# A change to a kernel

A Trainium2 kernel in raw Bass. Each change is traced through the code before it is run; then its result is given, and at the end why.

## The inputs

From the reference program:

~~~python
kernel_name = 'mk_adaln_ffn_d1_seqx_r4_e0216b'
_drawn_inputs = setup_inputs
def setup_inputs(seed: int=0):
    np.random.seed(seed)
    _w = jnp.asarray
    def _rec_inputs():
        import jax
        import jax.numpy as jnp
        _rk = jax.random.key(seed)
        x = -7.109e-05 + 0.9999 * jax.random.normal(jax.random.fold_in(_rk, 1), (64, 64, 512), jnp.float32)
        _lenS = 64 - jax.random.randint(jax.random.fold_in(_rk, 7), (64,), 0, max(1, 64 // 4) + 1, jnp.int32)
        _lenS2 = 64 - jax.random.randint(jax.random.fold_in(_rk, 8), (64,), 0, max(1, 64 // 4) + 1, jnp.int32)
        itok_B_1_198 = jax.random.randint(jax.random.fold_in(_rk, 11), (64,), 1, 199, jnp.int32)
        return (x, itok_B_1_198)
    x, itok_B_1_198 = _rec_inputs()
    def _L0_cond_setup():
        import jax, jax.numpy as jnp
        import numpy as np
        B, C, T = (128, 64, 512)
        S, D = (200, 64)
        key = jax.random.key(seed)
        k1, k2, k3 = jax.random.split(key, 3)
        x = jax.random.normal(k1, (B, C, T), dtype=jnp.float32)
        conditions = jax.random.randint(k2, (B,), 0, S, dtype=jnp.int64)
        weights = jax.random.normal(k3, (S, C, D), dtype=jnp.float32) / jnp.sqrt(jnp.float32(C))
        return {'x': x, 'conditions': conditions, 'weights': weights}
    _L0_cond_all = _L0_cond_setup()
    _L0_cond_in = {k: v for k, v in _L0_cond_all.items() if k in ('weights',)}
    del _L0_cond_all
    def _L0_ffn_setup():
        import jax, jax.numpy as jnp
        import numpy as np
        B, T, D = (1, 256, 512)
        F_DIM = 352
        E = 8
        TOPK = 2
        key = jax.random.key(seed)
        ks = jax.random.split(key, 5)
        x = jax.random.normal(ks[0], (B, T, D), dtype=jnp.float32)
        gate_w = jax.random.normal(ks[1], (E, D), dtype=jnp.float32) * 0.02
        gate_proj = jax.random.normal(ks[2], (E, F_DIM, D), dtype=jnp.float32) * 0.02
        up_proj = jax.random.normal(ks[3], (E, F_DIM, D), dtype=jnp.float32) * 0.02
        down_proj = jax.random.normal(ks[4], (E, D, F_DIM), dtype=jnp.float32) * 0.02
        return {'x': x, 'gate_w': gate_w, 'gate_proj': gate_proj, 'up_proj': up_proj, 'down_proj': down_proj}
    _L0_ffn_all = _L0_ffn_setup()
    _L0_ffn_in = {k: v for k, v in _L0_ffn_all.items() if k in ('gate_w', 'gate_proj', 'up_proj', 'down_proj')}
    del _L0_ffn_all
    return {'x': x, 'itok_B_1_198': itok_B_1_198, 'L0_cond_weights': _L0_cond_in['weights'], 'L0_ffn_gate_w': _L0_ffn_in['gate_w'], 'L0_ffn_gate_proj': _L0_ffn_in['gate_proj'], 'L0_ffn_up_proj': _L0_ffn_in['up_proj'], 'L0_ffn_down_proj': _L0_ffn_in['down_proj']}
def setup_inputs(seed=0):
    import zlib
    import numpy as np
    out = dict(_drawn_inputs(seed))
    spreads = {}
    factors = {}
    for name, (base, spread) in spreads.items():
        noise = np.random.default_rng([zlib.crc32(name.encode()), seed]).standard_normal(out[name].shape)
        drawn = base * np.exp(spread * noise) if base else spread * noise
        out[name] = jnp.asarray(drawn.astype(out[name].dtype))
    for name, factor in factors.items():
        out[name] = (out[name] * factor).astype(out[name].dtype)
    return out
~~~

## The kernel

This version passes the check below. Parts that the changes do not touch are left out, as marked.

~~~python
from contextlib import ExitStack
import concourse.bass as bass
from concourse import mybir
P = 128
ALU = mybir.AluOpType
ACT = mybir.ActivationFunctionType
AX = mybir.AxisListType
F32 = mybir.dt.float32
BF16 = mybir.dt.bfloat16
F16 = mybir.dt.float16
I32 = mybir.dt.int32
TOPK = 2
GROUP = 4
XSLOTS = 4
BIG = 1.0e30
PRODUCTS = ((0, 0), (0, 1), (1, 0))
MANT = float(1 << 23)
N2_MIN = 67 * MANT
S_EXP = 205 * MANT
INV_EXP = 49 * MANT
# ... lines 21 to 27 stand in the diff
    KD = T // P
    NT = N // P
    NG = NT // GROUP
    FC = -(-F // P)
    FR = F - (FC - 1) * P
    TILES = TOPK * NT + E - 1
    META = T
    GU, DN = KD * 2 * F, FC * T
    ROW = T + 16
    assert 2 * C == P and KD * P == T and NG == E == 8 and FC == 3 and (TILES - 3) % XSLOTS == 0
    x2s = nc.dram_tensor("x2s", [N + P, ROW], F32, kind="Internal")
    with ExitStack() as ctx:
        def sb(name, shape, dt=F32):
            return ctx.enter_context(nc.sbuf_tensor(name, shape, dt))
        def sem(name):
            return ctx.enter_context(nc.semaphore(name))
        bank = [ctx.enter_context(nc.psum_tensor(f"bank{i}", [P, 512], F32)) for i in range(8)]
        before = sb("before", [P, P], BF16)
# ... lines 46 to 50 left out
        rev_e = sb("rev_e", [P, NT, E])
# ... lines 52 to 55 left out
        tile_m = sb("tile_m", [P, TOPK, NT])
        idx_lane = sb("idx_lane", [P, 1])
        cond_f = sb("cond_f", [P, NT])
        cond_i = sb("cond_i", [P, NT], I32)
# ... lines 60 to 66 stand in the diff
        QW = TILES + 1
        A1 = max(NT * P, W)
        A2 = A1 + (HN * P + 3 * HN * QW) // 2
# ... lines 70 to 81 stand in the diff
        s_x = sb("s_x", [P, GROUP], I32)
        n2_w = sb("n2_w", [P, 2])
        k_w = sb("k_w", [P, 2], I32)
        s_w = [sb(f"s_w{s}", [P, 2], I32) for s in range(2)]
        inv_w = sb("inv_w", [P, 2, E], I32)
        inv_t = sb("inv_t", [P, 2, TILES + 1])
        lg, lg2, eq, cand = [arena[:, A2 + i * NT * E:A2 + (i + 1) * NT * E].rearrange("p (n e) -> p n e", e=E)
                             for i in range(4)]
        top = sb("top", [P, TOPK, NT])
        first = sb("first", [P, NT])
        gap = sb("gap", [P, NT])
        gap_e = sb("gap_e", [P, NT])
        den = sb("den", [P, NT])
        tw = sb("tw", [P, TOPK, NT])
        tw_all = sb("tw_all", [P, NT, E])
        hot = [sb(f"hot{k}", [P, NT, E]) for k in range(TOPK)]
        member = sb("member", [P, E, NT], BF16)
# ... lines 99 to 139 left out
        n2_h = [sb(f"n2_h{s}", [P, 1]) for s in range(2)]
        k_h = sb("k_h", [P, 1], I32)
        s_h = [sb(f"s_h{s}", [P, 1], I32) for s in range(2)]
        inv_h = [sb(f"inv_h{s}", [P, 1], I32) for s in range(2)]
# ... lines 144 to 154 stand in the diff
        ps_hT = bank[7][:, :].bitcast(F16)
        ps_n2 = bank[6][:, 0:2]
        consts = sem("consts")
        gw_in = sem("gw_in")
        cond_in = sem("cond_in")
        idx_ready = sem("idx_ready")
# ... lines 161 to 173 stand in the diff
        n2_ps = sem("n2_ps")
        w_scale = sem("w_scale")
        w_hi = sem("w_hi")
        w_lo = sem("w_lo")
# ... lines 178 to 184 stand in the diff
        x2_lo = sem("x2_lo")
        lg_ps = sem("lg_ps")
        gap_done = sem("gap_done")
# ... lines 188 to 195 stand in the diff
        hot_done = sem("hot_done")
        list_ps = sem("list_ps")
        list_done = sem("list_done")
# ... lines 199 to 215 left out
        sc_done = sem("sc_done")
        k_step = sem("k_step")
        inv_done = sem("inv_done")
# ... lines 219 to 259 stand in the diff
        @block.gpsimd
        def _(pool):
            dmas = pool.alloc_register("dmas")
# ... lines 263 to 265 left out
            pool.memset(ident_h[:, :], 0.0).then_inc(zeroed, 1)
            pool.memset(before[:, :], 1.0).then_inc(zeroed, 1)
            pool.memset(ones[:, :], 1.0).then_inc(consts, 1)
            pool.iota(lane[:, :], [[0, 1]], base=0, channel_multiplier=1,
                      allow_small_or_imprecise_dtypes=True).then_inc(consts, 1)
            pool.iota(lane_pad[:, :], [[0, 1]], base=N, channel_multiplier=1,
                      allow_small_or_imprecise_dtypes=True).then_inc(consts, 1)
            pool.iota(rev_e[:, :, :], [[0, NT], [-1, E]], base=E, channel_multiplier=0,
                      allow_small_or_imprecise_dtypes=True).then_inc(consts, 1)
            pool.iota(iota_e[:, :], [[1, E]], base=0, channel_multiplier=0,
                      allow_small_or_imprecise_dtypes=True).then_inc(consts, 1)
            pool.iota(iota_r[:, :], [[1, P]], base=0, channel_multiplier=0,
                      allow_small_or_imprecise_dtypes=True).then_inc(consts, 1)
            pool.iota(iota_q[:, :], [[1, QW]], base=0, channel_multiplier=0,
                      allow_small_or_imprecise_dtypes=True).then_inc(consts, 1)
            pool.iota(iota_j[:, :], [[1, QW]], base=0, channel_multiplier=0,
# ... lines 282 to 291 stand in the diff
                               pattern=[[1, P]], channel_multiplier=-1).then_inc(consts, 1)
            pool.wait_ge(idx_ready, 2)
            def pick(g, s, n):
                wait(pool, pick_ld[s], n * 16 * GROUP)
                wait(pool, diag_done, g - 1)
                pool.tensor_copy(pick_idx[s][:, :], cond_i[:, bass.ds(g * GROUP, GROUP)]).then_inc(idx_copied, 1)
# ... lines 298 to 309 left out
            for half in range(2 * TOPK):
                pool.wait_ge(eq_done, half + 1)
                wait(pool, list_ps, half * 2 * HN)
                for val, ent in ((val_t, ent_t), (val_p, ent_v)):
                    ins = pool.tensor_tensor(val, hot_q, ent[:, half * HN:(half + 1) * HN].unsqueeze(2)
                                             .to_broadcast([P, HN, QW]), ALU.mult)
                ins.then_inc(hot_done, 1)
            pool.wait_ge(list_done, 1)
            pool.wait_ge(pads_out, 32)
            for s in range(2):
                pool.wait_ge(rows_st[s], 16 * NG // 2)
            def gather(j, u, copies):
                pool.tensor_copy(g_idx[u][:, :], list_i[:, bass.ds(j, 1)]).then_inc(pool_idx, 1)
                pool.wait_ge(pool_idx, copies)
# ... lines 324 to 327 left out
            def scatter(j, s, copies):
# ... lines 329 to 333 left out
                pool.indirect_dma_start(
                    out=out[:, :], out_offset=bass.IndirectOffsetOnAxis(ap=s_idx[:, :], axis=0),
                    in_=y[s], in_offset=None, compute_op=ALU.add).then_inc(y_st, 16)
# ... lines 337 to 360 left out
        def _(act):
            with nc.allow_non_contiguous_dma(reason="ids of every other batch entry"):
                for b in range(2):
                    act.dma_start(cond_i[b * C:(b + 1) * C, :], cond[b:b + 1, :].to_broadcast([C, NT])).then_inc(cond_in, 16)
            def squares(e, s, n, stage, dump):
                act.wait_ge(w_ld[s], (n + 1) * 16)
# ... lines 367 to 372 stand in the diff
            def stage_of(e):
                return w_res[:, bass.ds((e + 1) * W, GU)], w_res[:, bass.ds((e + 1) * W + GU, DN)]
            def place_of(e):
                return w_res[:, bass.ds(e * W, GU)], w_res[:, bass.ds(e * W + GU, DN)]
            def high(e, s, stage):
                act.wait_ge(w_scale, e + 1)
                wait(act, w_lo, e)
                for m in range(2):
# ... lines 381 to 435 stand in the diff
            def evac_x(j, s):
                act.wait_ge(xT_ps, j + 1)
                act.activation(xgT[s], ps_xT, ACT.Copy).then_inc(xT_done, 1)
            def evac_h(j, s):
                act.wait_ge(hT_ps, j + 1)
                full = 2 * (FC - 1) * P
                act.activation(hT[s][:, 0:full], ps_hT[:, 0:full], ACT.Copy).then_inc(hT_done, 1)
                act.activation(hT[s][0:FR, full:full + 2 * P], ps_hT[0:FR, full:full + 2 * P],
                               ACT.Copy).then_inc(hT_done, 1)
            def hidden(j, s):
# ... lines 446 to 448 left out
                act.activation(sg[s], ps_g[s][:, 0:F], ACT.Silu, scale=sc_gu[s][:, 0:1]).then_inc(sg_done, 1)
                act.wait_ge(h_done, j + 1)
                act.activation(sq, h[s], ACT.Square, accum_out=n2_h[s][:, 0:1]).then_inc(h_sq, 1)
                act.wait_ge(h_scale, j + 1)
                act.activation(h_half[s][:, 0, :], h[s], ACT.Copy,
                               scale=s_h[s][:, 0:1].bitcast(F32)).then_inc(h_hi, 1)
# ... lines 455 to 474 left out
        def _(pe):
            pe.wait_ge(gw_in, 16)
            def sum_lanes(e):
# ... lines 478 to 522 stand in the diff
            def list_half(half):
                pe.wait_ge(hot_done, half + 1)
                for t in range(HN):
                    for v, val in enumerate((val_p, val_t)):
# ... lines 527 to 538 stand in the diff
            pe.wait_ge(list_done, 1)
            def transpose_x(j, u, n):
                pe.wait_ge(xg_ld[u % XSLOTS], 16 * (n + 1))
                wait(pe, xT_done, j)
                halves = xg[u % XSLOTS][:, 0:T].bitcast(F16)
                for v in range(2):
                    for c in range(KD):
                        tr = pe.transpose(ps_xT[:, v, c, :], halves[:, v * T + c * P:v * T + (c + 1) * P], ident_h[:, :])
                tr.then_inc(xT_ps, 1)
            def gate_up(j, s, at, chunks):
# ... lines 549 to 551 left out
                for c in chunks:
                    for n, (vx, vw) in enumerate(PRODUCTS):
                        for b, ps in ((0, ps_g), (1, ps_u)):
                            mm = pe.matmul(ps[s][:, 0:F], xgT[s][:, vx, c, :],
                                           w_16[:, bass.ds(at + vw * W + (2 * c + b) * F, F)],
                                           start=(c == 0 and n == 0), stop=(c == KD - 1 and n == len(PRODUCTS) - 1))
                if KD - 1 in chunks:
                    mm.then_inc(gu_ps, 1)
            def transpose_h(j, s):
# ... lines 561 to 563 left out
                for c in range(FC):
                    w = P if c < FC - 1 else FR
                    for v in range(2):
                        tr = pe.transpose(ps_hT[0:w, (2 * c + v) * P:(2 * c + v + 1) * P],
                                          h_half[s][:, v, c * P:c * P + w], ident_h[:, :])
                tr.then_inc(hT_ps, 1)
            def down(j, s, at):
                pe.wait_ge(hT_done, 2 * (j + 1))
                wait(pe, y_done, j - 1)
                for c in range(FC):
                    w = P if c < FC - 1 else FR
                    for n, (vh, vw) in enumerate(PRODUCTS):
                        mm = pe.matmul(ps_y[s][:, :], hT[s][0:w, (2 * c + vh) * P:(2 * c + vh + 1) * P],
# ... lines 577 to 581 left out
            def step(j, u, n_next, last=False):
                s = u % 2
                at = weights_of(j)
# ... lines 585 to 595 left out
            pe.wait_ge(w_lo, E)
# ... lines 597 to 606 left out
        def _(dve):
            done = [0]
            def link(ins, base=0):
                done[0] += 1
                ins.then_inc(rt, 1)
                dve.wait_ge(rt, base + done[0])
            link(dve.memset(zero_row, 0.0))
            dve.memset(ones_f[:, :], 1.0).then_inc(zeroed, 1)
            dve.wait_ge(cond_in, 32)
            dve.wait_ge(consts, POOL_CONSTS)
            link(dve.tensor_copy(cond_f[:, :], cond_i[:, :]))
            link(dve.tensor_scalar(idx_lane[:, :], lane[:, :], float(C), -float(C), ALU.is_ge, ALU.mult))
            link(dve.tensor_tensor(idx_lane[:, :], idx_lane[:, :], lane[:, :], ALU.add))
            dve.tensor_scalar(cond_i[:, :], cond_f[:, :], float(C), idx_lane[:, 0:1], ALU.mult,
                              ALU.add).then_inc(idx_ready, 2)
# ... lines 622 to 641 stand in the diff
                dve.sem_inc(w_scale, 1)
            def low(e, s, stage, parts=(0, 1)):
                dve.wait_ge(w_hi, e + 1)
                for m in parts:
                    lo, w = ((0, GU), (GU, DN))[m]
                    at = e * (2 * W) + lo
                    ins = dve.scalar_tensor_tensor(out=w_16[:, bass.ds(at + W, w)], in0=stage[m],
                                                   scalar=s_w[s][:, m:m + 1].bitcast(F32), in1=w_16[:, bass.ds(at, w)],
                                                   op0=ALU.mult, op1=ALU.subtract)
                if 1 in parts:
# ... lines 652 to 662 stand in the diff
                    c = slice(b * C, (b + 1) * C)
# ... lines 664 to 722 stand in the diff
            link(dve.tensor_tensor(slots, cum, tot, ALU.subtract))
            link(dve.tensor_tensor(slots, ps_rank, slots, ALU.add))
            ends = cum.rearrange("p (e n) -> p e n", e=E)[:, :, NT - 1]
# ... lines 726 to 750 left out
            def one_hot(half):
                wait(dve, hot_done, half)
                wait(dve, list_ps, half * 2 * HN)
                for out_m, iota, ent, w in ((hot_q, iota_q, ent_q, QW), (hot_r, iota_r, ent_r, P)):
                    eq_ins = dve.tensor_tensor(out_m, iota[:, :].unsqueeze(1).to_broadcast([P, HN, w]),
                                               ent[:, half * HN:(half + 1) * HN].unsqueeze(2)
# ... lines 757 to 764 stand in the diff
            link(dve.tensor_scalar(exp_f[:, :], exp_f[:, :], float(E - 1), None, ALU.min))
# ... lines 766 to 784 stand in the diff
                                          in1=list_f[:, :], op0=ALU.mult, op1=ALU.add))
            link(dve.tensor_copy(list_i[:, :], list_f[:, :]))
            dve.sem_inc(list_done, 1)
            scale_w(E - 2, 0)
            low(E - 2, 0, stage_of(E - 2))
# ... lines 790 to 795 left out
            def weight(j, u, n):
# ... lines 797 to 799 left out
                dve.tensor_tensor(tmp_e[:, :], xg[u][:, META:META + E],
                                  exp_hot[:, bass.ds(j, 1), :].rearrange("p a e -> p (a e)"), ALU.mult).then_inc(tw_step, 1)
                wait(dve, h_done, j - 1)
                wait(dve, sg_done, j - 1)
                dve.tensor_tensor(sc_gu[u % 2][:, :], xg[u][:, META + E:META + E + 1],
                                  inv_t[:, 0, bass.ds(j, 1)], ALU.mult).then_inc(sc_done, 1)
                dve.wait_ge(tw_step, j + 1)
                dve.tensor_reduce(tw_t[u][:, :], tmp_e[:, :], AX.X, ALU.add).then_inc(tw_done, 1)
            def hidden(j, u):
# ... lines 809 to 813 left out
                dve.scalar_tensor_tensor(out=h[s], in0=ps_u[s][:, 0:F], scalar=sc_gu[s][:, 0:1], in1=sg[s],
                                         op0=ALU.mult, op1=ALU.mult).then_inc(h_done, 1)
# ... lines 816 to 832 left out
                dve.scalar_tensor_tensor(out=h_half[s][:, 1, :], in0=h[s], scalar=s_h[s][:, 0:1].bitcast(F32),
                                         in1=h_half[s][:, 0, :], op0=ALU.mult, op1=ALU.subtract).then_inc(h_lo, 1)
            def scaled(j, u):
# ... lines 836 to 839 left out
                dve.tensor_scalar(y[s], ps_y[s][:, :], sc_y[s][:, 0:1], None, ALU.mult).then_inc(y_done, 1)
# ... lines 841 to 851 left out
def kernel(x, itok_B_1_198, L0_cond_weights, L0_ffn_gate_w, L0_ffn_gate_proj, L0_ffn_up_proj, L0_ffn_down_proj):
# ... lines 853 to 855 left out
    B, C, T = x.shape
    E, F, _ = L0_ffn_gate_proj.shape
    N = B * C
    flat = np.ascontiguousarray(x).reshape(N, T)
    def chunked(w):
        return np.transpose(np.asarray(w).reshape(E, F, T // 128, 128), (0, 3, 2, 1))
    gate_up = np.stack([chunked(L0_ffn_gate_proj), chunked(L0_ffn_up_proj)], axis=3).reshape(E, 128, -1)
    FC = -(-F // 128)
    down = np.zeros((E, FC * 128, T), dtype=np.asarray(L0_ffn_down_proj).dtype)
    down[:, 0:F] = np.transpose(np.asarray(L0_ffn_down_proj), (0, 2, 1))
# ... lines 866 to 871 stand in the diff
        "weights": np.concatenate([gate_up, down], axis=2),
    }
    nc = bacc.Bacc("TRN2", target_bir_lowering=False, num_devices=1)
# ... lines 875 to 880 left out
~~~

## The check

Each version is built for the chip and then run in the instruction-level simulator with its race detector on. The run must end, and the outputs must be finite and agree with the reference within bounds. A version can fail by a data race, a semaphore race, a deadlock, NaN or inf, wrong values, a read of memory that it has not written, or a refusal by the build. The simulator fills memory that was never written with NaN and refuses most reads of bytes that still belong to an earlier tile.

## Change 1, to the kernel above

~~~diff
--- before.py
+++ after.py
@@ -21,7 +21,7 @@
 def wait(eng, sem, count):
     if not isinstance(count, int) or count > 0:
         eng.wait_ge(sem, count)
-def adaln_moe(nc, x, cond, cond_w, gate_w, weights, F, out):
+def adaln_moe(nc, x, xT, cond, cond_w, gate_w, weights, F, out):
     N, T = x.shape
     C = cond_w.shape[1]
     E, W = weights.shape[0], weights.shape[2]
@@ -60,7 +60,6 @@
         spare = sb("spare", [P, FC * P + F])
         zero_row = spare[:, 0:ROW]
         gw_sb = sb("gw_sb", [P, KD, E])
-        ident_f = sb("ident_f", [P, P])
         w_res = sb("w_res", [P, E * W])
         w_16 = w_res[:, :].bitcast(F16)
         HN = NT // 2
@@ -70,12 +69,17 @@
         A3 = A2 + 4 * NT * E
         arena = sb("arena", [P, max(A3 + 3 * NT * E, A1 + GROUP * P + W, A1 + 8 * T + QW * E)])
         w_last = arena[:, 0:W]
-        X0 = E * W - NT * T
+        XT_SLOTS = 4
+        X0 = E * W - XT_SLOTS * GROUP * T
+        def x_slot(g):
+            return (g, 1) if g < 2 else (2 + g % 2, g // 2)
         w_pick = [arena[:, A1 + s * GROUP * C:A1 + (s + 1) * GROUP * C].rearrange("p (g c) -> p g c", c=C)
                   for s in range(2)]
         w_dump = arena[:, A1 + GROUP * P:A1 + GROUP * P + W]
         rows = [sb(f"rows{s}", [P, GROUP, ROW]) for s in range(2)]
         pick_idx = [sb(f"pick_idx{s}", [P, GROUP], I32) for s in range(2)]
+        xT_in = [rows[s][:, :, :].rearrange("p g t -> p (g t)")[:, 0:KD * GROUP * P]
+                 .rearrange("p (c n) -> p c n", c=KD) for s in range(2)]
         xg_sb = sb("xg_sb", [P, NT, E])
         n2_x = sb("n2_x", [P, GROUP])
         k_x = sb("k_x", [P, GROUP], I32)
@@ -144,11 +148,12 @@
         sc_y = [sb(f"sc_y{s}", [P, 1]) for s in range(2)]
         tw_t = [sb(f"tw_t{s}", [P, 1]) for s in range(XSLOTS)]
         y = [rows[1][:, s, 0:T] for s in range(2)]
-        ps_t = ps_x2 = bank[0:4]
-        ps_xg = bank[4][:, 0:NT * E].rearrange("p (n e) -> p n e", e=E)
-        ps_lg = bank[5][:, 0:NT * E].rearrange("p (n e) -> p n e", e=E)
+        X_BANKS = 6
+        ps_x2 = bank[0:X_BANKS]
+        ps_xg = [bank[s][:, 0:GROUP * E].rearrange("p (n e) -> p n e", e=E) for s in range(2)]
+        ps_lg = [bank[4 + s][:, 0:NT // 2 * E].rearrange("p (n e) -> p n e", e=E) for s in range(2)]
         ps_rank, ps_tot = bank[7][:, 0:E * NT], bank[7][:, E * NT:2 * E * NT]
-        ps_list = bank[5][:, 0:2 * QW]
+        ps_list = bank[7][:, 0:2 * QW]
         ps_g, ps_u = bank[0:2], bank[2:4]
         ps_y = bank[4:6]
         ps_xT = bank[6][:, :].bitcast(F16).rearrange("p (v c n) -> p v c n", v=2, c=KD)
@@ -161,13 +166,10 @@
         idx_copied = sem("idx_copied")
         zeroed = sem("zeroed")
         pads_out = sem("pads_out")
-        x_ld = [sem(f"x_ld{s}") for s in range(2)]
+        xT_ld = [sem(f"xT_ld{s}") for s in range(2)]
+        x_ld = [sem(f"x_ld{s}") for s in range(XT_SLOTS)]
         pick_ld = [sem(f"pick_ld{s}") for s in range(2)]
         rows_st = [sem(f"rows_st{s}") for s in range(2)]
-        t_ps = sem("t_ps")
-        t_act = sem("t_act")
-        t_dve = sem("t_dve")
-        xg_mm = sem("xg_mm")
         x_st = sem("x_st")
         w_ld = [sem(f"w_ld{s}") for s in range(2)]
         w_sq = sem("w_sq")
@@ -178,7 +180,7 @@
         x_sq = sem("x_sq")
         x_scale = sem("x_scale")
         diag_done = sem("diag_done")
-        diag_zero = sem("diag_zero")
+        xg_ps = sem("xg_ps")
         xg_done = sem("xg_done")
         x2_ps = sem("x2_ps")
         x2_hi = sem("x2_hi")
@@ -188,8 +190,6 @@
         gap_exp = sem("gap_exp")
         routed = sem("routed")
         meta_done = sem("meta_done")
-        x_steps = sem("x_steps")
-        w_steps = sem("w_steps")
         rt = sem("rt")
         ranks_ps = sem("ranks_ps")
         eq_done = sem("eq_done")
@@ -219,41 +219,64 @@
         scy_done = sem("scy_done")
         y_done = sem("y_done")
         y_st = sem("y_st")
-        POOL_CONSTS = 12
+        POOL_CONSTS = 11
         block = ctx.enter_context(nc.Block())
         @block.sync
         def _(sp):
             sp.dma_start(gw_sb[:, :, :], gate_w).then_inc(gw_in, 16)
-            def load(g, s, n):
-                wait(sp, t_ps, (g - 1) * GROUP)
-                sp.dma_start(w_res[:, bass.ds(X0 + g * GROUP * T, GROUP * T)].rearrange("p (i t) -> p i t", t=T),
-                             x[bass.ds(g * GROUP * P, GROUP * P), :].rearrange("(i p) t -> p i t", p=P))\
-                    .then_inc(x_ld[s], 16)
-            def load_w(e, s, stage):
+            def load_xT(g):
+                wait(sp, xg_ps, g - 1)
+                sp.dma_start(xT_in[g % 2], xT[:, g * GROUP * P:(g + 1) * GROUP * P]
+                             .rearrange("(c p) n -> p c n", p=P)).then_inc(xT_ld[g % 2], 16)
+            def load_x(g):
+                slot, _ = x_slot(g)
+                if g >= XT_SLOTS:
+                    sp.wait_ge(x2_ps, (g - 1) * GROUP)
+                at = X0 + slot * GROUP * T
+                sp.dma_start(w_res[:, at:at + GROUP * T].rearrange("p (i t) -> p i t", t=T),
+                             x[g * GROUP * P:(g + 1) * GROUP * P, :].rearrange("(i p) t -> p i t", p=P))\
+                    .then_inc(x_ld[slot], 16)
+            def load_w(e):
+                stage = w_res[:, (e + 1) * W:(e + 2) * W] if e < E - 1 else w_last
                 wait(sp, w_sq, e - 1)
-                sp.dma_start(stage, weights[bass.ds(e, 1)].rearrange("e p w -> p (e w)")).then_inc(w_ld[s], 16)
-            def store(g, s, n):
+                sp.dma_start(stage, weights[e]).then_inc(w_ld[e % 2], 16)
+            def store(g):
+                s = g % 2
                 sp.wait_ge(x2_hi, (g + 1) * GROUP)
                 sp.wait_ge(x2_lo, (g + 1) * GROUP)
                 sp.wait_ge(meta_done, g + 1)
                 sp.dma_start(x2s[bass.ds(g * GROUP * P, GROUP * P), :]
                              .rearrange("(i p) t -> p i t", p=P), rows[s][:, :, :]).then_inc(rows_st[s], 16)
-            for n in range(4):
-                for s in range(2):
-                    load(2 * n + s, s, n)
-                if n < 3:
-                    load_w(n, n % 2, w_res[:, (n + 1) * W:(n + 2) * W])
-            def turn(n, s):
-                sp.wait_ge(x2_ps, (2 * n + 2) * GROUP)
-                load_w(n + 3, s, w_res[:, bass.ds((n + 4) * W, W)])
-                if isinstance(n, int) and n == NG // 2 - 1:
-                    load_w(E - 1, 1, w_last)
-                for i in range(2):
-                    store(2 * n + i, i, n)
-                sp.dma_start(out[bass.ds(n * (N // 4), N // 4), :], x[bass.ds(n * (N // 4), N // 4), :])\
+            def residual(i):
+                sp.dma_start(out[i * (N // 4):(i + 1) * (N // 4), :], x[i * (N // 4):(i + 1) * (N // 4), :])\
                     .then_inc(x_st, 16)
-            for n in range(4):
-                turn(n, (n + 3) % 2)
+            load_xT(0)
+            for g in range(1, NG):
+                load_xT(g)
+                if g < 6:
+                    load_w(g - 1)
+            for g in range(XT_SLOTS):
+                load_x(g)
+            load_x(4)
+            load_w(5)
+            store(0)
+            load_x(5)
+            store(1)
+            load_x(6)
+            store(2)
+            residual(0)
+            load_x(7)
+            store(3)
+            residual(1)
+            store(4)
+            residual(2)
+            store(5)
+            sp.wait_ge(x2_ps, NT)
+            load_w(6)
+            load_w(7)
+            store(6)
+            store(7)
+            residual(3)
             sp.wait_ge(zeroed, 1)
             sp.dma_start(x2s[N:N + P, :], zero_row).then_inc(pads_out, 16)
             sp.dma_start(out[N:N + P, :], zero_row[:, 0:T]).then_inc(pads_out, 16)
@@ -282,10 +305,7 @@
                       allow_small_or_imprecise_dtypes=True).then_inc(consts, 1)
             pool.iota(tile_m[:, :, :], [[0, TOPK], [1, NT]], base=-NT, channel_multiplier=0,
                       allow_small_or_imprecise_dtypes=True).then_inc(consts, 1)
-            pool.memset(ident_f[:, :], 0.0).then_inc(zeroed, 1)
-            pool.wait_ge(zeroed, 4)
-            pool.affine_select(out=ident_f[:, :], in_=ident_f[:, :], compare_op=ALU.not_equal, fill=1.0, base=0,
-                               pattern=[[-1, P]], channel_multiplier=1).then_inc(consts, 1)
+            pool.wait_ge(zeroed, 3)
             pool.affine_select(out=ident_h[:, :], in_=ident_h[:, :], compare_op=ALU.not_equal, fill=1.0, base=0,
                                pattern=[[-1, P]], channel_multiplier=1).then_inc(consts, 1)
             pool.affine_select(out=before[:, :], in_=before[:, :], compare_op=ALU.is_ge, fill=0.0, base=-1,
@@ -367,6 +387,10 @@
                 wait(act, w_scale, e)
                 act.activation(dump[0], stage[0], ACT.Square, accum_out=n2_w[:, 0:1])
                 act.activation(dump[1], stage[1], ACT.Square, accum_out=n2_w[:, 1:2]).then_inc(w_sq, 1)
+            def exp(half):
+                act.wait_ge(gap_done, half + 1)
+                part = slice(half * HN, (half + 1) * HN)
+                act.activation(gap_e[:, part], gap[:, part], ACT.Exp).then_inc(gap_exp, 1)
             def planes(e, v):
                 at = e * (2 * W) + v * W
                 return w_16[:, bass.ds(at, GU)], w_16[:, bass.ds(at + GU, DN)]
@@ -381,55 +405,45 @@
                     hi = act.activation(planes(e, 0)[m], stage[m], ACT.Copy, scale=s_w[s][:, m:m + 1].bitcast(F32))
                 hi.then_inc(w_hi, 1)
             dump = w_dump[:, 0:GU], w_dump[:, GU:W]
-            def copies(g, s):
-                for i in range(0, GROUP, 2):
-                    act.wait_ge(t_ps, g * GROUP + i + 1)
-                    wait(act, xg_mm, (g - 2) * GROUP + i + 1)
-                    act.activation(rows[s][:, i, 0:T], ps_t[i][:, :], ACT.Copy).then_inc(t_act, 1)
-            def transposed(n, s):
-                copies(2 * n, 0)
-                if not isinstance(n, int) or n > 0:
-                    squares(n - 1, s, (n - 1 - s) // 2 if isinstance(n, int) else 0, stage_of(n - 1), dump)
-                copies(2 * n + 1, 1)
-                if not isinstance(n, int) or n > 0:
-                    high(n - 1, s, stage_of(n - 1))
-            for n in range(4):
-                transposed(n, (n + 1) % 2)
-            act.wait_ge(xg_mm, NT)
-            act.activation(xg_sb[:, :, :], ps_xg, ACT.Copy).then_inc(xg_done, 1)
-            def row_squares(g, s, n):
+            for g in range(NG):
+                act.wait_ge(xg_ps, g + 1)
+                act.activation(xg_sb[:, g * GROUP:(g + 1) * GROUP, :], ps_xg[g % 2], ACT.Copy).then_inc(xg_done, 1)
+                if 3 <= g:
+                    high(g - 3, (g - 3) % 2, stage_of(g - 3))
+                if g == 6:
+                    exp(0)
+                if 2 <= g < 7:
+                    squares(g - 2, g % 2, (g - 2) // 2, stage_of(g - 2), dump)
+            def row_squares(g):
+                s = g % 2
                 wait(act, x_scale, g)
-                wait(act, rows_st[s], n * 16)
+                wait(act, rows_st[s], g // 2 * 16)
+                if g < 2:
+                    act.wait_ge(xg_ps, NG)
                 for i in range(GROUP):
-                    act.wait_ge(x2_ps, g * GROUP + i + 1)
-                    act.activation(rows[s][:, i, 0:T], ps_x2[i][:, :], ACT.Square,
+                    t = g * GROUP + i
+                    act.wait_ge(x2_ps, t + 1)
+                    act.activation(rows[s][:, i, 0:T], ps_x2[t % X_BANKS][:, :], ACT.Square,
                                    accum_out=n2_x[:, i:i + 1]).then_inc(x_sq, 1)
-            def row_high(g, s):
+            def row_high(g):
                 act.wait_ge(x_scale, g + 1)
                 for i in range(GROUP):
-                    act.activation(rows[s][:, i, 0:T // 2].bitcast(F16), ps_x2[i][:, :], ACT.Copy,
-                                   scale=s_x[:, i:i + 1].bitcast(F32)).then_inc(x2_hi, 1)
-            def conditioned(n, s):
-                row_squares(2 * n, 0, n)
-                if isinstance(n, int) and n == 0:
-                    act.wait_ge(gap_done, 1)
-                    act.activation(gap_e[:, :], gap[:, :], ACT.Exp).then_inc(gap_exp, 1)
-                row_high(2 * n, 0)
-                if not isinstance(n, int) or n > 0:
-                    e = n + 2
-                    wait(act, w_lo, e)
-                    squares(e, s, (e - s) // 2, stage_of(e), place_of(e))
-                row_squares(2 * n + 1, 1, n)
-                row_high(2 * n + 1, 1)
-                if not isinstance(n, int) or n > 0:
-                    high(e, s, stage_of(e))
-            for n in range(4):
-                conditioned(n, n % 2)
+                    act.activation(rows[g % 2][:, i, 0:T // 2].bitcast(F16), ps_x2[(g * GROUP + i) % X_BANKS][:, :],
+                                   ACT.Copy, scale=s_x[:, i:i + 1].bitcast(F32)).then_inc(x2_hi, 1)
+            for g in range(NG):
+                row_squares(g)
+                if g == 0:
+                    exp(1)
+                row_high(g)
+                if g == 4:
+                    act.wait_ge(w_lo, 5)
+                    squares(5, 1, 2, stage_of(5), place_of(5))
+                if g == 5:
+                    high(5, 1, stage_of(5))
             act.wait_ge(w_lo, E - 2)
             squares(E - 2, 0, E // 2 - 1, stage_of(E - 2), place_of(E - 2))
             high(E - 2, 0, stage_of(E - 2))
             last = w_last[:, 0:GU], w_last[:, GU:W]
-            act.wait_ge(list_ps, 2 * TOPK * NT)
             act.wait_ge(list_done, 1)
             squares(E - 1, 1, E // 2 - 1, last, dump)
             high(E - 1, 1, last)
@@ -478,45 +492,44 @@
                 pe.wait_ge(w_sq, e + 1)
                 wait(pe, w_scale, e)
                 pe.matmul(ps_n2, ones_f[:, 0:P], n2_w[:, :], start=True, stop=True).then_inc(n2_ps, 1)
-            def transpose(g, s, n):
-                pe.wait_ge(x_ld[s], (n + 1) * 16)
+            def router(g):
+                s = g % 2
+                pe.wait_ge(xT_ld[s], (g // 2 + 1) * 16)
+                wait(pe, xg_done, g - 1)
                 for i in range(GROUP):
-                    wait(pe, (t_act, t_dve)[i % 2], 2 * (g - 1) + i // 2 + 1)
                     for c in range(KD):
-                        tr = pe.transpose(ps_t[i][:, c * P:(c + 1) * P],
-                                          w_res[:, bass.ds(X0 + (g * GROUP + i) * T + c * P, P)], ident_f[:, :])
-                    tr.then_inc(t_ps, 1)
-                    if i >= 2:
-                        router(g * GROUP + i - 2, i - 2, s)
-                    elif not isinstance(g, int) or g > 0:
-                        router(g * GROUP + i - 2, i + 2, 1 - s)
-            def router(t, i, s):
-                pe.wait_ge((t_act, t_dve)[i % 2], 2 * ((t - i) // GROUP) + i // 2 + 1)
-                for c in range(KD):
-                    mm = pe.matmul(ps_xg[:, t, :], rows[s][:, i, c * P:(c + 1) * P], gw_sb[:, c, :],
-                                   start=(c == 0), stop=(c == KD - 1))
-                mm.then_inc(xg_mm, 1)
-            pe.wait_ge(consts, POOL_CONSTS)
-            for n in range(4):
-                for s in range(2):
-                    transpose(2 * n + s, s, n)
-                if n > 0:
-                    sum_lanes(n - 1)
-            for i in (2, 3):
-                router(NT - GROUP + i, i, 1)
+                        mm = pe.matmul(ps_xg[s][:, i, :], xT_in[s][:, c, i * P:(i + 1) * P], gw_sb[:, c, :],
+                                       start=(c == 0), stop=(c == KD - 1))
+                mm.then_inc(xg_ps, 1)
+            def logits(g):
+                pe.wait_ge(xg_done, g + 1)
+                pe.wait_ge(diag_done, g + 1)
+                half, first_tile = g // (NG // 2), g % (NG // 2) * GROUP
+                for i in range(GROUP):
+                    t = g * GROUP + i
+                    mm = pe.matmul(ps_lg[half][:, first_tile + i, :], arena[:, t * P:(t + 1) * P], xg_sb[:, t, :],
+                                   start=True, stop=True)
+                mm.then_inc(lg_ps, 1)
+            for g in range(NG):
+                router(g)
+                if g > 0:
+                    logits(g - 1)
+                if 2 <= g < 7:
+                    sum_lanes(g - 2)
+            logits(NG - 1)
             def condition(g):
+                slot, loads = x_slot(g)
+                pe.wait_ge(x_ld[slot], loads * 16)
                 for i in range(GROUP):
-                    wait(pe, x2_hi, (g - 1) * GROUP + i + 1)
-                    wait(pe, x2_lo, (g - 1) * GROUP + i + 1)
-                    pe.matmul(ps_x2[i][:, :], arena[:, bass.ds((g * GROUP + i) * P, P)],
-                              w_res[:, bass.ds(X0 + (g * GROUP + i) * T, T)], start=True, stop=True).then_inc(x2_ps, 1)
-            pe.wait_ge(xg_done, 1)
-            pe.wait_ge(diag_done, NG)
-            for t in range(NT):
-                mm = pe.matmul(ps_lg[:, t, :], arena[:, t * P:(t + 1) * P], xg_sb[:, t, :], start=True, stop=True)
-            mm.then_inc(lg_ps, 1)
+                    t = g * GROUP + i
+                    at = X0 + (slot * GROUP + i) * T
+                    wait(pe, x2_hi, t - X_BANKS + 1)
+                    wait(pe, x2_lo, t - X_BANKS + 1)
+                    pe.matmul(ps_x2[t % X_BANKS][:, :], arena[:, t * P:(t + 1) * P], w_res[:, at:at + T],
+                              start=True, stop=True).then_inc(x2_ps, 1)
+            pe.wait_ge(xg_done, NG)
             condition(0)
-            pe.wait_ge(routed, 1)
+            pe.wait_ge(routed, 2)
             mem = member[:, :, :].rearrange("p e n -> p (e n)")
             pe.matmul(ps_rank, before[:, :], mem, start=True, stop=True)
             pe.matmul(ps_tot, ones[:, :], mem, start=True, stop=True).then_inc(ranks_ps, 1)
@@ -527,12 +540,12 @@
                         pe.matmul(ps_list[:, v * QW:(v + 1) * QW], hot_r[:, t, :], val[:, t, :],
                                   start=(half == 0 and t == 0 and v == 0),
                                   stop=(half == 3 and t == HN - 1), skip_group_check=True).then_inc(list_ps, 1)
-            condition(1)
-            for n in range(1, 4):
-                condition(2 * n)
-                sum_lanes(n + 2)
-                condition(2 * n + 1)
-                list_half(n - 1)
+            for g in range(1, NG):
+                condition(g)
+                if g in (2, 4, 5):
+                    list_half({2: 0, 4: 1, 5: 2}[g])
+                if g == 5:
+                    sum_lanes(5)
             list_half(3)
             sum_lanes(E - 2)
             sum_lanes(E - 1)
@@ -622,20 +635,13 @@
             for s in range(2):
                 link(dve.memset(rows[s][:, :, T:ROW], 0.0))
             link(dve.memset(arena[:, 0:NT * P], 0.0))
-            def steps(sem, base):
-                count = [0]
-                def lk(ins):
-                    count[0] += 1
-                    ins.then_inc(sem, 1)
-                    dve.wait_ge(sem, base + count[0])
-                return lk
             def scale(n2_bits, k, s_bits, inv_bits, lk):
                 lk(dve.tensor_scalar(k, n2_bits, N2_MIN, MANT, ALU.max, ALU.add))
                 lk(dve.tensor_scalar(k, k, 24, None, ALU.logical_shift_right))
                 lk(dve.tensor_scalar(s_bits, k, -MANT, S_EXP, ALU.mult, ALU.add))
                 lk(dve.tensor_scalar(inv_bits, k, MANT, INV_EXP, ALU.mult, ALU.add))
             def scale_w(e, s):
-                lk = steps(w_steps, 4 * e)
+                lk = link
                 dve.wait_ge(n2_ps, e + 1)
                 wait(dve, w_lo, e - 1)
                 scale(ps_n2.bitcast(I32), k_w[:, :], s_w[s][:, :], inv_w[:, :, bass.ds(e, 1)].rearrange("p m e -> p (m e)"), lk)
@@ -652,11 +658,6 @@
                     ins.then_inc(w_lo, 1)
             def stage_of(e):
                 return w_res[:, bass.ds((e + 1) * W, GU)], w_res[:, bass.ds((e + 1) * W + GU, DN)]
-            def copies(g, s):
-                for i in range(1, GROUP, 2):
-                    dve.wait_ge(t_ps, g * GROUP + i + 1)
-                    wait(dve, xg_mm, (g - 2) * GROUP + i + 1)
-                    dve.tensor_copy(rows[s][:, i, 0:T], ps_t[i][:, :]).then_inc(t_dve, 1)
             def diagonal(g, s, n):
                 dve.wait_ge(pick_ld[s], (n + 1) * 16 * GROUP)
                 for b in range(2):
@@ -664,59 +665,65 @@
                     blocks = arena[c, bass.ds(g * GROUP * P, GROUP * P)].rearrange("p (i n) -> p i n", n=P)[:, :, c]
                     copy = dve.tensor_copy(blocks, w_pick[s][c, :, :])
                 copy.then_inc(diag_done, 1)
-            for n in range(4):
-                copies(2 * n, 0)
-                if n > 0:
-                    diagonal(2 * n - 1, 1, n - 1)
-                if n > 1:
-                    low(n - 2, n % 2, stage_of(n - 2))
-                copies(2 * n + 1, 1)
-                diagonal(2 * n, 0, n)
-                if n > 0:
-                    scale_w(n - 1, (n - 1) % 2)
-            diagonal(NG - 1, 1, NG // 2 - 1)
-            def row_scale(g, s, n):
+            def spread(a):
+                return a.unsqueeze(2).to_broadcast([P, HN, E])
+            def top_two(half):
+                part = slice(half * HN, (half + 1) * HN)
+                dve.wait_ge(lg_ps, (half + 1) * NG // 2)
+                link(dve.tensor_copy(lg[:, part, :], ps_lg[half]))
+                src = lg
+                for k in range(TOPK):
+                    link(dve.tensor_reduce(top[:, k, part], src[:, part, :], AX.X, ALU.max))
+                    link(dve.tensor_tensor(eq[:, part, :], src[:, part, :], spread(top[:, k, part]), ALU.is_equal))
+                    link(dve.tensor_tensor(cand[:, part, :], eq[:, part, :], rev_e[:, part, :], ALU.mult))
+                    link(dve.tensor_reduce(first[:, part], cand[:, part, :], AX.X, ALU.max))
+                    link(dve.tensor_tensor(hot[k][:, part, :], rev_e[:, part, :], spread(first[:, part]), ALU.is_equal))
+                    if k == 0:
+                        link(dve.scalar_tensor_tensor(out=lg2[:, part, :], in0=hot[k][:, part, :], scalar=-BIG,
+                                                      in1=lg[:, part, :], op0=ALU.mult, op1=ALU.add))
+                        src = lg2
+                dve.tensor_tensor(gap[:, part], top[:, 1, part], top[:, 0, part], ALU.subtract).then_inc(gap_done, 1)
+                dve.tensor_tensor(member[:, :, part].rearrange("p e n -> p n e"), hot[0][:, part, :], hot[1][:, part, :],
+                                  ALU.add).then_inc(routed, 1)
+            def softmax(half):
+                part = slice(half * HN, (half + 1) * HN)
+                dve.wait_ge(gap_exp, half + 1)
+                link(dve.tensor_scalar(den[:, part], gap_e[:, part], 1.0, None, ALU.add))
+                link(dve.reciprocal(tw[:, 0, part], den[:, part]))
+                link(dve.tensor_tensor(tw[:, 1, part], gap_e[:, part], tw[:, 0, part], ALU.mult))
+                link(dve.tensor_tensor(eq[:, part, :], hot[0][:, part, :], spread(tw[:, 0, part]), ALU.mult))
+                link(dve.tensor_tensor(cand[:, part, :], hot[1][:, part, :], spread(tw[:, 1, part]), ALU.mult))
+                link(dve.tensor_tensor(tw_all[:, part, :], eq[:, part, :], cand[:, part, :], ALU.add))
+            for g in range(NG):
+                if 3 <= g:
+                    low(g - 3, (g - 3) % 2, stage_of(g - 3))
+                diagonal(g, g % 2, g // 2)
+                if 2 <= g < 7:
+                    scale_w(g - 2, g % 2)
+                if g == 5:
+                    top_two(0)
+                if g == 7:
+                    softmax(0)
+            top_two(1)
+            def row_scale(g):
+                s = g % 2
                 dve.wait_ge(x_sq, (g + 1) * GROUP)
-                wait(dve, rows_st[s], n * 16)
+                wait(dve, rows_st[s], g // 2 * 16)
                 wait(dve, x2_lo, g * GROUP)
-                scale(n2_x[:, :].bitcast(I32), k_x[:, :], s_x[:, :],
-                      rows[s][:, :, META + E].bitcast(I32), steps(x_steps, 4 * g))
+                scale(n2_x[:, :].bitcast(I32), k_x[:, :], s_x[:, :], rows[s][:, :, META + E].bitcast(I32), link)
                 dve.sem_inc(x_scale, 1)
                 dve.tensor_copy(rows[s][:, :, META:META + E],
-                                tw_all[:, bass.ds(g * GROUP, GROUP), :]).then_inc(meta_done, 1)
-            def row_low(g, s):
+                                tw_all[:, g * GROUP:(g + 1) * GROUP, :]).then_inc(meta_done, 1)
+            def row_low(g):
                 for i in range(GROUP):
-                    dve.wait_ge(x2_hi, g * GROUP + i + 1)
-                    dve.scalar_tensor_tensor(out=rows[s][:, i, T // 2:T].bitcast(F16), in0=ps_x2[i][:, :],
-                                             scalar=s_x[:, i:i + 1].bitcast(F32), in1=rows[s][:, i, 0:T // 2].bitcast(F16),
+                    t = g * GROUP + i
+                    dve.wait_ge(x2_hi, t + 1)
+                    dve.scalar_tensor_tensor(out=rows[g % 2][:, i, T // 2:T].bitcast(F16), in0=ps_x2[t % X_BANKS][:, :],
+                                             scalar=s_x[:, i:i + 1].bitcast(F32),
+                                             in1=rows[g % 2][:, i, 0:T // 2].bitcast(F16),
                                              op0=ALU.mult, op1=ALU.subtract).then_inc(x2_lo, 1)
-            def spread(a):
-                return a.unsqueeze(2).to_broadcast([P, NT, E])
-            own = link
-            dve.wait_ge(lg_ps, 1)
-            own(dve.tensor_copy(lg, ps_lg))
-            src = lg
-            for k in range(TOPK):
-                own(dve.tensor_reduce(top[:, k, :], src, AX.X, ALU.max))
-                own(dve.tensor_tensor(eq, src, spread(top[:, k, :]), ALU.is_equal))
-                own(dve.tensor_tensor(cand, eq, rev_e[:, :, :], ALU.mult))
-                own(dve.tensor_reduce(first[:, :], cand, AX.X, ALU.max))
-                own(dve.tensor_tensor(hot[k][:, :, :], rev_e[:, :, :], spread(first[:, :]), ALU.is_equal))
-                if k == 0:
-                    own(dve.scalar_tensor_tensor(out=lg2, in0=hot[k][:, :, :], scalar=-BIG, in1=lg,
-                                                 op0=ALU.mult, op1=ALU.add))
-                    src = lg2
-            dve.tensor_tensor(gap[:, :], top[:, 1, :], top[:, 0, :], ALU.subtract).then_inc(gap_done, 1)
-            dve.tensor_tensor(member[:, :, :].rearrange("p e n -> p n e"), hot[0][:, :, :], hot[1][:, :, :],
-                              ALU.add).then_inc(routed, 1)
-            dve.wait_ge(gap_exp, 1)
-            own(dve.tensor_scalar(den[:, :], gap_e[:, :], 1.0, None, ALU.add))
-            own(dve.reciprocal(tw[:, 0, :], den[:, :]))
-            own(dve.tensor_tensor(tw[:, 1, :], gap_e[:, :], tw[:, 0, :], ALU.mult))
-            own(dve.tensor_tensor(eq, hot[0][:, :, :], spread(tw[:, 0, :]), ALU.mult))
-            own(dve.tensor_tensor(cand, hot[1][:, :, :], spread(tw[:, 1, :]), ALU.mult))
-            own(dve.tensor_tensor(tw_all[:, :, :], eq, cand, ALU.add))
-            row_scale(0, 0, 0)
+            softmax(1)
+            row_scale(0)
             dve.wait_ge(ranks_ps, 1)
             link(dve.tensor_copy(tot, ps_tot))
             link(dve.tensor_tensor_scan(cum, ones_f[:, :], tot, 0.0, ALU.mult, ALU.add))
@@ -757,8 +764,7 @@
                                                .to_broadcast([P, HN, w]), ALU.is_equal)
                 eq_ins.then_inc(eq_done, 1)
             one_hot(0)
-            row_low(0, 0)
-            low(2, 0, stage_of(2))
+            row_low(0)
             link(dve.tensor_tensor(over, iota_j[:, :].unsqueeze(2).to_broadcast([P, QW, E]),
                                    t_end[:, :].unsqueeze(1).to_broadcast([P, QW, E]), ALU.is_ge))
             link(dve.tensor_reduce(exp_f[:, :], over, AX.X, ALU.add))
@@ -766,19 +772,15 @@
             link(dve.tensor_copy(exp_i[:, :], exp_f[:, :]))
             link(dve.tensor_tensor(exp_hot[:, :, :], iota_e[:, :].unsqueeze(1).to_broadcast([P, QW, E]),
                                    exp_f[:, :].unsqueeze(2).to_broadcast([P, QW, E]), ALU.is_equal))
-            row_scale(1, 1, 0)
-            row_low(1, 1)
-            for n in range(1, 4):
-                e = n + 2
-                row_scale(2 * n, 0, n)
-                if n > 1:
-                    low(e - 1, (e - 1) % 2, stage_of(e - 1))
-                row_low(2 * n, 0)
-                scale_w(e, e % 2)
-                row_scale(2 * n + 1, 1, n)
-                row_low(2 * n + 1, 1)
-                one_hot(n)
-            low(5, 1, stage_of(5))
+            for g in range(1, NG):
+                row_scale(g)
+                row_low(g)
+                if g in (2, 4, 5):
+                    one_hot({2: 1, 4: 2, 5: 3}[g])
+                if g == 5:
+                    scale_w(5, 1)
+                if g == 6:
+                    low(5, 1, stage_of(5))
             dve.wait_ge(list_ps, 2 * TOPK * NT)
             link(dve.tensor_scalar(list_f[:, :], ps_list[:, 0:QW], lane_pad[:, 0:1], None, ALU.add))
             link(dve.scalar_tensor_tensor(out=list_f[:, :], in0=ps_list[:, QW:2 * QW], scalar=float(P),
@@ -866,6 +868,7 @@
     down = np.transpose(down.reshape(E, FC, 128, T), (0, 2, 1, 3)).reshape(E, 128, -1)
     arrays = {
         "x": flat,
+        "xT": np.ascontiguousarray(flat.T),
         "cond": np.ascontiguousarray(np.asarray(itok_B_1_198).reshape(B // 2, 2).T),
         "cond_w": np.ascontiguousarray(L0_cond_weights).reshape(-1, C),
         "gate_w": np.ascontiguousarray(np.transpose(np.asarray(L0_ffn_gate_w).reshape(E, T // 128, 128), (2, 1, 0))),
~~~

### Trace

1. The hunks, in order.
   - Signature gains `xT`.
   - `ident_f` goes.
   - `X0` is now sized for `XT_SLOTS = 4`; `x_slot` and `xT_in` (a view of `rows[s]`) appear.
   - PSUM: `ps_x2` takes banks 0-5, `ps_xg` banks 0-1, `ps_lg` banks 4-5, `ps_list` bank 7.
   - Semaphores: `xT_ld`, four `x_ld` and `xg_ps` come; `t_ps`, `t_act`, `t_dve`, `xg_mm`, `diag_zero`, `x_steps` and `w_steps` go.
   - `POOL_CONSTS` is 11; the SP load order is rewritten.
   - Pool: the `ident_f` memset and select go, and the `zeroed` wait is 3.
   - ACT, PE and DVE bodies: the transposes go, a router on `xT_in` comes, routing is split in halves, and x2 rotates over six banks.
   - Host: array `xT`.

2. Sizes. T=512, N=4096, NT=32, NG=8, GROUP=4, KD=4, F=352, W=4*2*352+3*512=4352, ROW=528. E*W=34816 and X0=34816-8192=26624. Slots 0..3 start at 26624, 28672, 30720 and 32768. Stages 0-4 end at 6W=26112, below X0. Stage 5 is 26112..30464, over slots 0 and 1 only. Stage 6 is 30464..34816, over the end of slot 1 and slots 2 and 3.

3. Do the weight loads clobber live x? `load_w(5)` follows `load_x(4)`, whose `sp.wait_ge(x2_ps, (g - 1) * GROUP)` is 12, so groups 0-2 are consumed. `load_w(6)` and `load_w(7)` follow `sp.wait_ge(x2_ps, NT)`. `load_x(4)` to slot 2 waits for 12 (group 2), `load_x(5)` to slot 3 for 16, `load_x(6)` for 20, `load_x(7)` for 24. `x_slot` gives load counts 1,1,1,1,2,2,3,3, matching the increments. This closes.

4. Constants. Dropping the `ident_f` select takes one `consts` increment, 12 to 11. `zeroed` receives `ident_h`, `before` and `ones_f`, which is 3. Both agree.

5. `xT_in`: the view is `rows[s][:, :, :].rearrange("p g t -> p (g t)")[:, 0:KD * GROUP * P]`, flat elements 0..2047 of the 2112 in `rows[s]`. One row of `rows[s]` is 528 wide, so the flat view includes columns 512..527 of row 0 (flat 512..527), of row 1 (1040..1055) and of row 2 (1568..1583). Row 3 holds 1584..2111, so its columns up to 463 are in the view. Who else touches the three strips?
   DVE still has, unchanged at its start, `for s in range(2): link(dve.memset(rows[s][:, :, T:ROW], 0.0))`. That writes exactly columns 512..527 of every row of both buffers.

6. Is that memset ordered with the DMA? On SP the first instruction is the `gw_sb` load, then `load_xT(0)`: `wait(sp, xg_ps, g - 1)` has count -1, and the helper emits no wait when count is not above 0. `load_xT(1)` has count 0, so again no wait. Both DMAs start at once, writing `rows[0]` and `rows[1]`.
   On DVE, before the memset: `link(dve.memset(zero_row, 0.0))`, the memset of `ones_f`, waits on `cond_in` 32 and `consts` 11, and four index operations. None waits on `xT_ld`, and nothing on SP waits on `rt` or any DVE signal before these DMAs. `zeroed` is waited on by SP only near its end. Before the change, `rows` was first written at column range 0:T, so the strips were not shared.
   So a DMA write and a VectorE memset cover the same bytes (flat 512..527 and so on) with no path between them. The Trainium skill's overview page says the engines run in parallel and synchronize only through semaphores, so queue timing gives no order.

7. Does the router also meet it? `router(0)` waits `xT_ld[0]` 16 and reads `xT_in[0][:, c, i * P:(i + 1) * P]`. Flat 512..527 is c=1, i=0, tokens 0..15 (row stride GROUP*P=512). It does not wait on DVE for g=0, so the PE read is unordered with the memset too. If the memset lands after the DMA, those features read zero and the logits of some tokens change. That is a second consequence of the same overlap.

8. Row reuse later: does ACT overwrite `xT_in` before the router has finished? `row_squares` has `if g < 2: act.wait_ge(xg_ps, NG)`. In `row_scale`, DVE writes the meta columns only after `x_sq`, which follows. This closes.

9. The arena: `w_dump` is 4864..9216 and lg/lg2/eq/cand start at A2=4352+2752=7104. Does `squares` race with `top_two(0)`? DVE reaches `top_two(0)` at g=5 after `scale_w(3)`, whose `n2_ps` 4 follows `w_sq` 4. `squares(4)` on ACT follows `exp(0)`, which waits `gap_done` 1; after it only `top` and `hot`, outside the arena, are read. `softmax(0)` at g=7 follows `scale_w(4)`, hence `w_sq` 5. This closes.

10. Banks. `condition(0)` on banks 0-3 waits `xg_done` NG, clearing `ps_xg`. Group 1 uses banks 4 and 5 after `routed` 2, and both `ps_lg` halves are copied out before that. `ps_list` overwrites bank 7 only after `hot_done` 1, which follows `one_hot(0)`, behind DVE's linked read of `ps_tot` and `ps_rank`. No conflict appears.

11. Deadlock. SP: `load_w(2)` needs `w_sq` 1, from ACT g=2, which needs `router(2)`, whose `load_xT(2)` was issued earlier. `load_x(6)` needs condition(4), which needs group 3's first rows, which need `store(1)`, issued before. `list_half` 0, 1 and 2 at PE g=2, 4, 5 follow `one_hot` 0, 1 and 2 on DVE; `one_hot(3)` at DVE g=5 needs `list_ps` 96 from `list_half(2)`. Nothing cycles.

12. Weighing. The surviving memset of `rows[s][:, :, T:ROW]` against the unguarded `load_xT(0)` and `load_xT(1)` is present on every schedule, at the start of the run, and both instruction streams up to there are printed in full. Wrong router logits are possible behind it, depending on which write lands last, but the unordered overlap is met first. The forecast is a data race in SBUF between the xT load (and the router's read) and the DVE memset.

Verdict before the run: it fails with a data race (chance of passing: 3 in 100).

### Result

The version failed with a data race.

~~~text
RaceCondition: Single-core race (core 0)
WRITE(rows0) without proper synchronization with prior op READ(rows0) which is PE instruction #2, but this WRITE is only synchronized with PE instructions through #0.
Prior Instruction I-995 :  PE Matmult out=[dt.float32@bank0_set:[[512, 128], [1, 8]]] in=[dt.float32@gw_sb_set+8:[[32, 128], [1, 8]], dt.float32@rows0_set+512:[[2112, 128], [1, 128]]] start_tensor_calc=False stop_tensor_calc=False tile_size=(128, 128) tile_position=(0, 0) 
Current Instruction I-3791 : DVE Memset out=[dt.float32@rows0_set+512:[[2112, 128], [528, 4], [1, 16]]] mode=Const constant=0  update:S[rt]++1
~~~

## Trying a fix

Steps 5 to 7 found it. The message's `rows0_set+512` with `[528, 4], [1, 16]` is the DVE strip memset; the prior read is router(0)'s `Matmult` at `gw_sb_set+8`, PE instruction #2, while DVE is synchronized only through #0. The memset must follow the last `xT_in` read, in both buffers.

~~~diff
--- before.py
+++ after.py
@@ -633,6 +633,4 @@
             dve.tensor_scalar(cond_i[:, :], cond_f[:, :], float(C), idx_lane[:, 0:1], ALU.mult,
                               ALU.add).then_inc(idx_ready, 2)
-            for s in range(2):
-                link(dve.memset(rows[s][:, :, T:ROW], 0.0))
             link(dve.memset(arena[:, 0:NT * P], 0.0))
             def scale(n2_bits, k, s_bits, inv_bits, lk):
@@ -706,4 +704,6 @@
                     softmax(0)
             top_two(1)
+            for s in range(2):
+                link(dve.memset(rows[s][:, :, T:ROW], 0.0))
             def row_scale(g):
                 s = g % 2
~~~

`top_two(1)` waits for `lg_ps` 8, which PE raises after router(7), and every router waited for its xT load. The moved memsets therefore follow all transfers and reads of both `xT_in` views. They still precede `row_scale(0)` and its `meta_done`, so the stores read initialized strips. ACT may write columns 0:T meanwhile, but those bytes are disjoint. The `rt` total is unchanged; the remaining risk is a second fault that the early stop hid. Chance of passing: 85 in 100.

The patched version passed the check.

The run confirms that moving both memsets cures the race in the simulator; the patched version was not run on a chip. The router on `xT_in` stays, and only the strips' early clearing is given up. "The memset must follow the last `xT_in` read" is too strong: SP could likely instead wait for the memsets before `load_xT(0)` and `load_xT(1)`, since `row_scale` rewrites columns 512..520, though some readers of 521..527 may be left out.

## Why change 1 failed

Accesses through two views of one buffer need an order wherever their bytes meet and at least one of them writes. Between two engines, or between an engine and a DMA that another engine issues, that order comes only through a semaphore. Before the change, the x data written into `rows` stayed in `0:T`, disjoint from the strip.

A chip is exposed too: the Trainium skill's overview page says that unsynced concurrent access to the same memory is a real hazard. Zeros landing between load and read would change the logits (not run).

The trace in hindsight. Step 5 decided it by setting the flat view against the surviving memset, and steps 6 and 7 found no ordering against the load DMA or the router's read. The message names the pair of step 7; the DMA pair of step 6 is not in it, but the code supports it. One aside in step 6 is loose: before the change the same memset of `T:ROW` also wrote `rows`, and it was the x data that stayed in `0:T`. The patched version keeps the loads, arena layout, banks and SP order of steps 3, 9, 10 and 11, so its pass supports those closings in the simulator.

To carry over. When a change reuses a buffer through a flat view, compare the view's ranges with every surviving access to that buffer, including early memsets of pad columns, and look for what orders each overlap in which at least one side writes.
